# A change to a kernel

A Trainium2 kernel in raw Bass. Each change is traced through the code before it is run; then its result is given, and at the end why.

## The inputs

From the reference program:

~~~python
kernel_name = 'mk_early_fusion_d1_tok_img512_r4_ea23ac'
~~~

The reference program's inputs, by name, type and shape:

~~~text
x: float32 [32, 3, 224, 224]
txt: float32 [32, 77, 128]
L0_tok_w: float32 [128, 768]
L0_tok_b: float32 [128]
L0_attn_w_qkv: float32 [384, 128]
L0_attn_b_qkv: float32 [384]
L0_attn_w_pre: float32 [8, 8]
L0_attn_w_post: float32 [8, 8]
L0_attn_w_out: float32 [128, 128]
L0_attn_b_out: float32 [128]
L0_ffn_Wg: float32 [128, 8]
L0_ffn_W1: float32 [8, 128, 512]
L0_ffn_b1: float32 [8, 512]
L0_ffn_W2: float32 [8, 512, 128]
L0_ffn_b2: float32 [8, 128]
L0_ffn_ln_g: float32 [128]
L0_ffn_ln_b: float32 [128]
L0_ffn_out_g: float32 [128]
L0_ffn_out_b: float32 [128]
~~~

## The kernel

This version passes the check below. Parts that the changes do not touch are left out, as marked.

~~~python
import numpy as np
import concourse.bass as bass
from concourse import mybir
from contextlib import ExitStack
B, C, IMG, P16 = 32, 3, 224, 16
HP = IMG // P16
TXT, D, NH, DH = 77, 128, 8, 16
NE, FH = 8, 512
NPATCH = HP * HP
N = NPATCH + TXT
R = NPATCH // 2
NT = 3
# ... lines 13 to 24 left out
TILES = (2 * B * N + NE * 127) // 128
# ... lines 26 to 29 left out
def early_fusion_kernel(nc, x, txt, w_tok, w_qkvr, b_qkr, b_v, w_pre, w_post, w_out, b_out, w_gate,
# ... lines 31 to 36 left out
    with ctx:
        def sb(name, shape, dt=f32):
            return ctx.enter_context(nc.sbuf_tensor(name, shape, dt))
# ... lines 40 to 47 left out
        wout = sb("wout", [D, D])
        bout = sb("bout", [R, D])
        wgate = sb("wgate", [D, NE])
        w1hi = sb("w1hi", [D, NE * FH], f32r)
        w1lo = sb("w1lo", [D, NE * FH], f32r)
        b1hl = sb("b1hl", [2, NE * FH], f32r)
        w2s = sb("w2s", [128, NE * FC * D])
        b2hl = sb("b2hl", [2, NE * D], f32r)
        lng = sb("lng", [D, 1])
        lnb = sb("lnb", [D, 1])
        outg = sb("outg", [R, D])
        outb = sb("outb", [R, D])
        cosT = sb("cosT", [D, 2, NP])
        idn = sb("idn", [128, 128])
        iot = sb("iot", [R, NE])
        mhalf = sb("mhalf", [R, NT])
        epsT = sb("epsT", [R, NT])
        mone = sb("mone", [R, NT])
        one3 = sb("one3", [R, NT])
        pk = sb("pk", [2, 2])
        one2 = sb("one2", [2, 128])
        ones2 = sb("ones2", [2, 128], f32r)
        cst = sb("cst", [R, 4, NT, NE])
        trf = sb("trf", [R, 2, R])
        trb = sb("trb", [R, 2, R], bf16)
        stage = sb("stage", [128, 2, 2048])
        xt = sb("xt", [KR + 1, HP * IMG])
        H0 = sb("H0", [R, NT, D])
        HB = sb("HB", [R, 2, NT, D])
        bst = sb("bst", [R, NT, 6])
        hold = sb("hold", [R, 1])
        holdp = sb("holdp", [R, 2 + UP])
        mv1 = sb("mv1", [R, NT, 2])
        rs1 = sb("rs1", [R, NT])
        xn = sb("xn", [R, NT, D])
        xnT = sb("xnT", [D, NP])
        xnR = sb("xnR", [D, 128 // RK, RK])
        rc = sb("rc", [D, 2, NP])
        rsn = sb("rsn", [D, 2, NP])
        qT = sb("qT", [D, 2, NP])
        kT = sb("kT", [D, NP])
        khi = sb("khi", [D, 2, NP], f32r)
        klo = sb("klo", [D, 2, NP], f32r)
        QR = 2
        qhi = sb("qhi", [D, QR, NP], f32r)
        qlo = sb("qlo", [D, QR, NP], f32r)
        V = sb("V", [128, FULL + 1, D])
        VP = sb("VP", [128, NH, FULL, D])
        VR = sb("VR", [128, NR, D])
        nmax = sb("nmax", [R, NH * NT])
        esum = sb("esum", [R, NH * NT])
        rsum = sb("rsum", [R, NH * NT])
        E = sb("E", [R, EB, NT, NP])
        ER = sb("ER", [R, NR, NT, 128])
        AT = sb("AT", [128, 2, FULL, NP])
        ATR = sb("ATR", [128, NR, NP])
        oT = sb("oT", [D, NP])
        H1 = sb("H1", [R, NT, D])
        mv2 = sb("mv2", [R, NT, 2])
        nr2 = sb("nr2", [R, 2, NT])
        kept = sb("kept", [R, B, 2, NT])
# ... lines 109 to 114 left out
        gl = sb("gl", [R, NT, NE])
# ... lines 116 to 132 left out
        slf = sb("slf", [R, 2, NT])
# ... lines 134 to 141 left out
        tabf = sb("tabf", [1, 4, TILES])
# ... lines 143 to 172 left out
        names = """tok_weights qkv_weights small_weights w1_loaded w2_loaded b1_loaded setup_gpsimd setup_vector vp_rest
            weights_rounded bias_steps x_loaded txt_loaded kept_h norm_kept rest av_rest tok_ps xnT_ps qk_ps v_ps h0 bn1 bn2 bn3
            stats1 stats2 stats3 rstd1 rstd1_steps xn xnT_sb hb rope qk_sb k_hi k_lo q_hi q_lo vb vp scores_ps
            max exp recip probs probsT_ps probsT_sb av_ps attn_sb proj_ps h1 rstd2 rstd2_steps y2 xhat x2T_ps
            x2T_sb gate_ps gate_sb top8 logit_gap gap_exp conf_steps masks both share_steps routed_cols rank_ps pos_steps pos_read
            slots scat0 scat1 table_steps table_ready tails row0 row1 row2 row3 xT_ps xa x_hi x_lo hidden_ps
            gelu hT_ps hT_sb out_ps out_sb cols place out0 out1 out2 out3 in0 in1 in2 in3 nr3 y3 t3
            rstd3 rstd3_steps carried residual3 c3 fin st0 st1 st2 st3"""
        S = {n: sem(n) for n in names.split()}
# ... lines 182 to 188 left out
        def behind(i, g, lag, has):
            if g < lag:
                return (i - 1, g - lag + NH) if has["res"] else None
# ... lines 192 to 194 left out
        def steps(eng, step):
            def peeled(i):
                step(i, i % 2, dict(attn=i < B, emb=i < B - 1, res=1 <= i <= B, rout=i >= 2, late=i >= 3,
                                     load=i < B - 2))
            every = dict(attn=True, emb=True, res=True, rout=True, late=True, load=True)
# ... lines 200 to 206 left out
        def slots(eng, total, stages, by_expert=()):
# ... lines 208 to 241 left out
        def _(sp):
# ... lines 243 to 252 left out
            def load_txt(b):
                if below(b, 1):
                    sp.wait_ge(S["setup_gpsimd"], 1)
                else:
                    sp.wait_ge(S["xn"], b)
                    sp.wait_ge(S["hb"], b)
# ... lines 259 to 268 left out
            def step(i, par, has):
                if has["load"]:
                    load(i + 2)
                if has["res"]:
# ... lines 273 to 278 left out
            sp.wait_ge(S["table_ready"], 1)
# ... lines 280 to 292 left out
            slots(sp, TILES, [(0, load_tile)])
# ... lines 294 to 305 left out
            def store(k, p):
                sp.wait_ge(S["fin"], k + 1)
                for t in range(NT):
                    n = R if t < 2 else TXT
                    sp.dma_start(out[k, t * R:t * R + n, :], fin[p][0:n, t, :]).then_inc(S[f"st{p}"], 16)
            slots(sp, B, [(3, load_image), (0, store)])
            for u in range(UP):
                sp.wait_ge(S[f"st{u}"], 12 * B)
        @block.gpsimd
        def _(pool):
# ... lines 316 to 319 left out
            g_.memset(mhalf[:], -0.5)
# ... lines 321 to 329 left out
            def norm1(b):
# ... lines 331 to 333 left out
                g_.tensor_tensor(rs1[:], rs1[:], mhalf[:], ALU.pow).then_inc(S["rstd1"], 1)
            def hb(b, par):
                pool.wait_ge(S["h0"], b + 1)
                pool.wait_ge(S["txt_loaded"], 16 * (b + 1))
                if not below(b, 2):
                    pool.wait_ge(S["h1"], b - 1)
                g_.tensor_tensor(HB[:, par], H0[:], bout[:].unsqueeze(1).broadcast_to([R, NT, D]),
                                 ALU.add).then_inc(S["hb"], 1)
            def rope_add(b, par, n):
                pool.wait_ge(S["rope"], 4 * b + 2 * n + 2)
                if n == 0:
                    if not below(b, 2):
                        pool.wait_ge(S["q_lo"], NH * (b - 1))
                    dst = qT[:, par]
                else:
                    if not below(b, 1):
                        pool.wait_ge(S["k_hi"], b)
                        pool.wait_ge(S["k_lo"], b)
                    dst = kT[:]
                g_.tensor_tensor(dst, rc[:, n, :], rsn[:, n, :], ALU.add).then_inc(S["qk_sb"], 1)
# ... lines 354 to 368 left out
                if at == 0 and not below(i, 1):
                    pool.wait_ge(S["probsT_ps"], AC * (i - 1) + (AC // NR) * (r + 1))
                g_.tensor_tensor(ER[:, r, :, at:at + RK], E[:, g % EB, :, FULL * 128:FULL * 128 + RK],
                                 rsum[:, NT * g:NT * g + NT].unsqueeze(2).broadcast_to([R, NT, RK]), ALU.mult
                                 ).then_inc(S["rest"], 1)
            def norm2(b):
                st = S["rstd2_steps"]
                pool.wait_ge(S["stats2"], b + 1)
                g_.tensor_tensor(tv2[:, 0], mv2[:, :, 1], epsT[:], ALU.add).then_inc(st, 1)
                pool.wait_ge(st, 6 * b + 1)
                g_.tensor_tensor(nr2[:, 0], tv2[:, 0], mhalf[:], ALU.pow).then_inc(st, 1)
                pool.wait_ge(st, 6 * b + 2)
                g_.tensor_tensor(nm2[:], mv2[:, :, 0], nr2[:, 0], ALU.mult)
                g_.tensor_tensor(tv2[:, 1], mv2[:, :, 1], nr2[:, 0], ALU.mult).then_inc(st, 1)
                pool.wait_ge(st, 6 * b + 3)
                g_.tensor_tensor(nr2[:, 1], nm2[:], mone[:], ALU.mult).then_inc(S["rstd2"], 1)
                g_.tensor_tensor(tv2[:, 2], tv2[:, 1], nr2[:, 0], ALU.mult).then_inc(st, 1)
                pool.wait_ge(st, 6 * b + 4)
                g_.tensor_tensor(tv2[:, 0], tv2[:, 2], epsT[:], ALU.add).then_inc(st, 1)
                pool.wait_ge(st, 6 * b + 5)
                g_.tensor_tensor(rr2[:], tv2[:, 0], mhalf[:], ALU.pow).then_inc(st, 1)
            def shares(j):
                st = S["share_steps"]
                pool.wait_ge(S["gap_exp"], j + 1)
                g_.tensor_tensor(ed1[:], ed[:], one3[:], ALU.add).then_inc(st, 1)
                pool.wait_ge(st, 5 * j + 1)
# ... lines 395 to 400 stand in the diff
                pool.wait_ge(st, 5 * j + 4)
                g_.tensor_tensor(cm[:].rearrange("p k t e -> p (k t) e"), mk[:].rearrange("p k t e -> p (k t) e"),
                                 cf[:].rearrange("p k t -> p (k t)").unsqueeze(2).broadcast_to([R, 2 * NT, NE]),
                                 ALU.mult)
                g_.tensor_tensor(dd[:], ms[:], tokb[:], ALU.mult).then_inc(st, 1)
            def routed_columns(j, par):
                pool.wait_ge(S["share_steps"], 5 * j + 5)
                pool.wait_ge(S["xhat"], j + 1)
                g_.tensor_tensor(xr[:, par, :, D:D + NE], cm[:, 0], cm[:, 1], ALU.add)
                g_.tensor_tensor(xr[:, par, :, D + NE:ROW], dd[:], mk[:, 1], ALU.add)
                g_.tensor_scalar(tokb[:], tokb[:], 2.0 * N, None, ALU.add).then_inc(S["routed_cols"], 1)
            def scatter(j, par, k):
                if k == 0:
                    pool.wait_ge(S["slots"], j + 1)
                    pool.wait_ge(S["xhat"], j + 1)
                    carry_wait(par)
                for t in range(NT):
                    rows = R if t < 2 else TXT
                    g_.indirect_dma_start(
                        out=routed, out_offset=bass.IndirectOffsetOnAxis(ap=slu[0:rows, par, k, t:t + 1], axis=0),
                        in_=xr[0:rows, par, t, :], in_offset=None).then_inc(S[f"scat{par}"], 16)
            norm1(0)
            hb(0, 0)
            rope_add(0, 0, 0)
            rope_add(0, 0, 1)
            vpost(0, range(4))
            vpost_rest(0, 0)
            def step(i, par, has):
                for g in range(NH):
                    head = behind(i, g, 1, has)
                    if head:
                        rest(*head)
                    if g == 1 and has["late"]:
                        scatter(i - 3, 1 - par, 1)
                    if g == 2:
                        if has["emb"]:
                            norm1(i + 1)
                        if has["attn"]:
                            vpost(i, (4, 5))
                    if g == 3 and has["attn"]:
                        vpost(i, (6, 7))
# ... lines 442 to 461 stand in the diff
            def scatter_out(t, u):
                if not below(t, UP):
                    pool.wait_ge(S["carried"], t - UP + 1)
                pool.wait_ge(S["out_sb"], t + 1)
                pool.wait_ge(S["place"], t + 1)
                carry_wait(2 + u).then_inc(S["carried"], 1)
                g_.indirect_dma_start(
                    out=results.rearrange("n (k d) -> (n k) d", k=2),
                    out_offset=bass.IndirectOffsetOnAxis(ap=du[:, u, :], axis=0), in_=OT[:, u, :], in_offset=None,
                    bounds_check=2 * B * N - 1, oob_is_err=False).then_inc(S[f"out{u}"], 16)
            slots(pool, TILES, [(0, scatter_out)])
            def residual3(k, p):
                pool.wait_ge(S["y3"], k + 1)
                g_.tensor_tensor(H3[p], H3[p], outb[:].unsqueeze(1).broadcast_to([R, NT, D]), ALU.add
                                 ).then_inc(S["residual3"], 1)
            def norm3(k, p):
                pool.wait_ge(S["stats3"], k + 1)
                g_.tensor_tensor(rs3[:, p], mv3[:, p, :, 1], epsT[:], ALU.add).then_inc(S["rstd3_steps"], 1)
                pool.wait_ge(S["rstd3_steps"], k + 1)
                g_.tensor_tensor(rs3[:, p], rs3[:, p], mhalf[:], ALU.pow).then_inc(S["rstd3"], 1)
            slots(pool, B, [(1, residual3), (0, norm3)])
        @block.scalar
        def _(act):
            for a in range(2):
                act.dma_start(stage[:, a, :], w1[:, a * 2048:(a + 1) * 2048]).then_inc(S["w1_loaded"], 16)
            for dst, src in ((w2s, w2), (pk, pick), (tio, tiota), (tailt, tail)):
# ... lines 488 to 556 left out
                    last = nc.scalar.activation(y2[:, t, :], H1[:, t, :], ACT.Identity, bias=nr2[:, 1, t:t + 1],
                                                scale=nr2[:, 0, t:t + 1])
                last.then_inc(S["y2"], 1)
            def xhat(j, par):
                act.wait_ge(S["y2"], j + 1)
                act.wait_ge(S["rstd2_steps"], 6 * j + 6)
                if not below(j, 2):
                    act.wait_ge(S[f"scat{par}"], 48 * (j - par))
                for t in range(NT):
                    last = nc.scalar.activation(xr[:, par, t, 0:D], y2[:, t, :], ACT.Copy, scale=rr2[:, t:t + 1])
                last.then_inc(S["xhat"], 1)
            normedT(0)
            k_hi(0, 0)
            q_hi(0, 0, 0)
            q_hi(0, 0, 1)
            def step(i, par, has):
                for g in range(NH):
                    if has["attn"]:
                        probs(i, g)
                    head = behind(i, g, 2, has)
                    if head:
                        probsT(*head)
                        if head[1] % 4 == 3:
                            restT(head[0], head[1] // 4)
                    if g == 2 and has["res"]:
                        attn_out(i - 1)
                    if g < NH - 2 and has["attn"]:
                        q_hi(i, par, g + 2)
                    if g >= NH - 2 and has["emb"]:
                        q_hi(i + 1, 1 - par, g + 2 - NH)
                    if g == 3 and has["rout"]:
                        act.wait_ge(S["logit_gap"], i - 1)
                        nc.scalar.activation(ed[:], dl[:], ACT.Exp).then_inc(S["gap_exp"], 1)
                    if g == 0 and has["rout"]:
                        x2_T(i - 2)
                    if g == 3 and has["emb"]:
                        normedT(i + 1)
                    if g == 5 and has["res"]:
                        normed2(i - 1)
                    if g == 6 and has["emb"]:
                        k_hi(i + 1, 1 - par)
                    if g == 7 and has["res"]:
                        xhat(i - 1, 1 - par)
            steps(act, step)
            def affine(t, u):
                act.wait_ge(S["xT_ps"], t + 1)
                if not below(t, 2):
                    act.wait_ge(S["x_lo"], t - 1)
                nc.scalar.activation(xa[:, u % 2], PS[:, u % 2, 0:D], ACT.Identity, bias=lnb[:, 0:1],
                                     scale=lng[:, 0:1]).then_inc(S["xa"], 1)
            def gelu(t, u):
                act.wait_ge(S["hidden_ps"], t + 1)
                if not below(t, 2):
                    act.wait_ge(S["hT_ps"], t - 1)
                nc.scalar.activation(hs[:, u % 2], PS[:, 2 + u % 2, :], ACT.Gelu_apprx_tanh).then_inc(S["gelu"], 1)
            def result(t, u):
                act.wait_ge(S["out_ps"], t + 1)
                act.wait_ge(S["cols"], t + 1)
                if not below(t, UP):
                    act.wait_ge(S[f"out{u}"], 4 * (t - u))
                nc.scalar.activation(OT[:, u], PS[:, 6 + u % 2, 0:D], ACT.Copy, scale=cd[:, u, 0:1]
                                     ).then_inc(S["out_sb"], 1)
            slots(act, TILES, [(2, affine), (1, gelu), (-1, result)])
# ... lines 620 to 628 left out
            slots(act, B, [(0, normed3)])
        @block.vector
        def _(dve):
# ... lines 632 to 638 left out
            v.tensor_copy(ones2[:], one2[:]).then_inc(S["setup_vector"], 1)
            dve.wait_ge(S["setup_vector"], 3)
            for a in range(2):
                v.tensor_tensor(w1lo[:, a * 2048:(a + 1) * 2048], stage[:, a, :],
                                w1hi[:, a * 2048:(a + 1) * 2048].bitcast(f32),
                                ALU.subtract).then_inc(S["weights_rounded"], 1)
            dve.wait_ge(S["w2_loaded"], 64)
            tmp = VP[0:2].rearrange("p h t d -> p (h t d)")
            bs = S["bias_steps"]
            for n, (dst, src, loaded) in enumerate(((b1hl[:, 0:2048], stage[0:2, 0], 32),
                                                    (b1hl[:, 2048:4096], stage[0:2, 1], 32),
                                                    (b2hl[:], stage[0:2, 0, 0:NE * D], 48))):
                cols = dst.shape[1]
                dve.wait_ge(S["b1_loaded"], loaded)
                v.tensor_copy(dst, src).then_inc(bs, 1)
                dve.wait_ge(bs, 4 * n + 1)
                v.tensor_tensor(tmp[:, 0:cols], src, dst.bitcast(f32), ALU.subtract).then_inc(bs, 1)
                dve.wait_ge(bs, 4 * n + 2)
                v.tensor_scalar(src, dst.bitcast(f32), pk[:, 0:1], None, ALU.mult).then_inc(bs, 1)
                dve.wait_ge(bs, 4 * n + 3)
                v.scalar_tensor_tensor(dst, tmp[:, 0:cols], pk[:, 1:2], src, ALU.mult, ALU.add).then_inc(bs, 1)
            dve.wait_ge(S["small_weights"], 16 * NSMALL)
            v.tensor_copy(trb[:], trf[:])
            v.tensor_copy(base[:], cst[:, 2, 0, :]).then_inc(S["setup_vector"], 1)
            def stats(src, mv, b, bn, done):
                for t in range(NT):
                    last = v.bn_stats(bst[:, t, :], src[:, t, :])
                last.then_inc(bn, 1)
                dve.wait_ge(bn, b + 1)
                v.tensor_copy(hold[:], bst[:, 0, 0:1])
# ... lines 669 to 675 stand in the diff
                else:
                    dve.wait_ge(S["hb"], b)
                v.tensor_copy(H0[:, 0:2, :], PS[0:R, MA, 0:2 * D].rearrange("p (t d) -> p t d", t=2)
                              ).then_inc(S["h0"], 1)
                dve.wait_ge(S["txt_loaded"], 16 * (b + 1))
                dve.wait_ge(S["h0"], b + 1)
                stats(H0, mv1, b, S["bn1"], S["stats1"])
            def normed(b):
                dve.wait_ge(S["rstd1"], b + 1)
                if not below(b, 1):
                    dve.wait_ge(S["xnT_ps"], b)
                for t in range(NT):
                    last = v.tensor_scalar(xn[:, t, :], H0[:, t, :], mv1[:, t, 0:1], rs1[:, t:t + 1],
                                           ALU.subtract, ALU.mult)
                last.then_inc(S["xn"], 1)
            def rope_mul(b, n):
                for m, (dst, bank) in enumerate(((rc, MA), (rsn, MB))):
                    dve.wait_ge(S["qk_ps"], 4 * b + 2 * n + m + 1)
                    if m == 0 and not below(b, 1):
                        dve.wait_ge(S["qk_sb"], 2 * b - 1 + n)
                    v.scalar_tensor_tensor(dst[:, n, :], PS[:, bank, 0:NP], bqk[:, 2 * n + m:2 * n + m + 1],
                                           cosT[:, m, :], ALU.add, ALU.mult).then_inc(S["rope"], 1)
            def values(b):
                dve.wait_ge(S["v_ps"], b + 1)
                if not below(b, 1):
                    dve.wait_ge(S["vp"], NH * b)
                    dve.wait_ge(S["vp_rest"], NR * b)
                v.tensor_tensor(V[:], PS[:, MA, 0:(FULL + 1) * D].rearrange("p (t d) -> p t d", d=D),
                                bv[:].unsqueeze(1).broadcast_to([128, FULL + 1, D]), ALU.add).then_inc(S["vb"], 1)
            def q_lo(i, par, g):
                dve.wait_ge(S["q_hi"], NH * i + g + 1)
                dve.wait_ge(S["qk_sb"], 2 * i + 1)
                v.scalar_tensor_tensor(qlo[:, g % QR, :], qT[:, par, :], wpre[:, g:g + 1],
                                       qhi[:, g % QR, :].bitcast(f32), ALU.mult, ALU.subtract).then_inc(S["q_lo"], 1)
            def k_lo(b, par):
                dve.wait_ge(S["k_hi"], b + 1)
                v.tensor_tensor(klo[:, par], kT[:], khi[:, par].bitcast(f32), ALU.subtract).then_inc(S["k_lo"], 1)
            def head_probs(i, g):
                dve.wait_ge(S["exp"], NT * (NH * i + g + 1))
                v.reciprocal(rsum[:, NT * g:NT * g + NT], esum[:, NT * g:NT * g + NT]).then_inc(S["recip"], 1)
                dve.wait_ge(S["recip"], NH * i + g + 1)
                for t in range(NT):
                    last = v.tensor_scalar(E[:, g % EB, t, 0:FULL * 128], E[:, g % EB, t, 0:FULL * 128],
                                           rsum[:, NT * g + t:NT * g + t + 1], None, ALU.mult)
                last.then_inc(S["probs"], 1)
            def head_max(i, g):
                for t in range(NT):
                    n = NT * g + t
                    dve.wait_ge(S["scores_ps"], NH * NT * i + n + 1)
                    v.tensor_reduce(nmax[:, n:n + 1], PS[0:R, t, 0:N], AX.X, ALU.max, negate=True
                                    ).then_inc(S["max"], 1)
            def residual(j, par):
                dve.wait_ge(S["proj_ps"], j + 1)
                dve.wait_ge(S["hb"], j + 1)
                if not below(j, 1):
                    dve.wait_ge(S["y2"], j)
                    dve.wait_ge(S["kept_h"], 16 * j)
                v.tensor_tensor(H1[:], PS[0:R, MB, 0:NT * D].rearrange("p (t d) -> p t d", t=NT), HB[:, par],
                                ALU.add).then_inc(S["h1"], 1)
                dve.wait_ge(S["h1"], j + 1)
                stats(H1, mv2, j, S["bn2"], S["stats2"])
            def keep(j):
# ... lines 738 to 747 stand in the diff
                    last = v.max(m8[:, t, :], gl[:, t, :])
                last.then_inc(S["top8"], 1)
                dve.wait_ge(S["top8"], j + 1)
                v.tensor_tensor(dl[:], m8[:, :, 1], m8[:, :, 0], ALU.subtract).then_inc(S["logit_gap"], 1)
                for t in range(NT):
                    last = v.max_index(ix8[:, t, :], m8[:, t, :], gl[:, t, :])
                last.then_inc(S["conf_steps"], 1)
            def experts(j):
                cs = S["conf_steps"]
                dve.wait_ge(cs, 3 * j + 1)
                v.tensor_copy(ixf[:].rearrange("p k t -> p t k"), ix8[:, :, 0:2]).then_inc(cs, 1)
                dve.wait_ge(cs, 3 * j + 2)
                v.tensor_tensor(eq[:].rearrange("p k t e -> p (k t) e"),
                                iot[:].unsqueeze(1).broadcast_to([R, 2 * NT, NE]),
                                ixf[:].rearrange("p k t -> p (k t)").unsqueeze(2).broadcast_to([R, 2 * NT, NE]),
                                ALU.is_equal).then_inc(cs, 1)
                dve.wait_ge(cs, 3 * j + 3)
                v.tensor_tensor(mk[:], eq[:], cst[:, 0:2], ALU.mult).then_inc(S["masks"], 1)
            def places(j, par):
                st = S["pos_steps"]
                dve.wait_ge(S["rank_ps"], j + 1)
                dve.wait_ge(S["routed_cols"], j + 1)
                v.tensor_tensor(ps_[:], PS[0:R, MB, 0:NT * NE].rearrange("p (t e) -> p t e", t=NT),
                                base[:].unsqueeze(1).broadcast_to([R, NT, NE]), ALU.add).then_inc(st, 1)
                dve.wait_ge(st, 3 * j + 1)
                for k in range(2):
                    v.tensor_tensor(sl[:, k], mk[:, k], ps_[:], ALU.mult)
                v.tensor_tensor(base[:], PS[0:R, MB, NT * NE:(NT + 1) * NE], base[:], ALU.add
                                ).then_inc(S["pos_read"], 1)
                dve.wait_ge(S["pos_read"], j + 1)
                v.tensor_reduce(slf[:], sl[:], AX.X, ALU.add).then_inc(st, 1)
                dve.wait_ge(st, 3 * j + 2)
# ... lines 780 to 786 stand in the diff
            values(0)
            k_lo(0, 0)
            q_lo(0, 0, 0)
            def step(i, par, has):
                for g in range(NH):
                    if has["attn"]:
# ... lines 793 to 823 stand in the diff
            done = [0]
            def then(ins):
                done[0] += 1
                ins.then_inc(ts, 1)
                dve.wait_ge(ts, done[0])
            region = cst[0:1, 2, 0, :]
            then(v.tensor_copy(basu[:], base[0:1, :]))
            then(v.tensor_tensor(cnt[:], base[0:1, :], region, ALU.subtract))
            then(v.tensor_scalar(cni[:, 0], cnt[:], 127.0, None, ALU.add))
            then(v.tensor_scalar(cni[:, 1], cni[:, 0], 7, None, ALU.logical_shift_right))
            then(v.tensor_copy(ntl[:], cni[:, 1]))
            then(v.tensor_copy(cum[:, 0:1], ntl[:, 0:1]))
            for e in range(1, NE):
                then(v.tensor_tensor(cum[:, e:e + 1], cum[:, e - 1:e], ntl[:, e:e + 1], ALU.add))
            then(v.tensor_tensor(adr[:, 0], cum[:], ntl[:], ALU.subtract))
            then(v.tensor_scalar(adr[:, 1], adr[:, 0], -128.0, None, ALU.mult))
            then(v.tensor_tensor(adr[:, 2], adr[:, 1], region, ALU.add))
            then(v.tensor_tensor(adr[:, 0, 0:NE - 1], adr[:, 2, 1:NE], adr[:, 2, 0:NE - 1], ALU.subtract))
            L = NE - 1
            then(v.tensor_tensor(cmp_[:], tio[:, 0].unsqueeze(2).broadcast_to([1, TILES, NE]),
                                 cum[:].unsqueeze(1).broadcast_to([1, TILES, NE]), ALU.is_ge))
            then(v.tensor_tensor(cda[:, :, 0:L], cmp_[:, :, 0:L],
                                 adr[:, 0, 0:L].unsqueeze(1).broadcast_to([1, TILES, L]), ALU.mult))
            then(v.tensor_reduce(tabf[:, 0], cmp_[:, :, 0:L], AX.X, ALU.add))
            then(v.tensor_reduce(tabf[:, 1], cda[:, :, 0:L], AX.X, ALU.add))
            then(v.tensor_tensor(tabf[:, 1], tabf[:, 1], tio[:, 1], ALU.add))
            then(v.tensor_scalar(tabf[:, 2], tabf[:, 1], -1.0, float(DUMMY), ALU.mult, ALU.add))
            then(v.tensor_tensor(tabf[:, 3], tabf[:, 2], cmp_[:, :, L], ALU.mult))
            then(v.tensor_tensor(tabf[:, 1], tabf[:, 1], tabf[:, 3], ALU.add))
            then(v.tensor_copy(tab[:, 0], tabf[:, 0]))
            then(v.tensor_copy(tab[:, 1], tabf[:, 1]))
            v.tensor_copy(hold[0:1], tabf[:, 0, 0:1]).then_inc(S["table_ready"], 1)
            def columns(t, u, e):
                dve.wait_ge(S[f"row{u}"], 4 * (t - u) + 16)
                if not below(t, UP):
                    dve.wait_ge(S[f"out{u}"], 4 * (t - u))
                v.tensor_copy(hold[:], mhalf[:, 0:1])
                v.tensor_copy(cd[:, u, :].unsqueeze(2),
                              XB[:, u, D:ROW].rearrange("p (k e) -> p k e", k=2)[:, :, bass.ds(e, 1)]
                              ).then_inc(S["cols"], 1)
                dve.wait_ge(S["cols"], t + 1)
                v.tensor_copy(du[:, u, :], cd[:, u, 1:2]).then_inc(S["place"], 1)
            def split(t, u):
                dve.wait_ge(S["xa"], t + 1)
                if not below(t, 2):
                    dve.wait_ge(S["hidden_ps"], t - 1)
                v.tensor_copy(xhi[:, u % 2], xa[:, u % 2]).then_inc(S["x_hi"], 1)
                dve.wait_ge(S["x_hi"], t + 1)
                v.tensor_tensor(xlo[:, u % 2], xa[:, u % 2], xhi[:, u % 2].bitcast(f32), ALU.subtract
                                ).then_inc(S["x_lo"], 1)
            def hiddenT(t, u):
                dve.wait_ge(S["hT_ps"], t + 1)
                if not below(t, 2):
                    dve.wait_ge(S["out_ps"], t - 1)
                v.tensor_copy(GT[:, u % 2], PS[:, 4 + u % 2, :]).then_inc(S["hT_sb"], 1)
            slots(dve, TILES, [(2, split), (1, columns), (0, hiddenT)], (columns,))
            def stats_back(k, p):
                if not below(k, UP):
                    dve.wait_ge(S["y3"], k - UP + 1)
                v.tensor_copy(nr3[:, p], kept[:, bass.ds(k, 1)].rearrange("p a n t -> p (a n) t")
                              ).then_inc(S["nr3"], 1)
            def sum3(k, p):
                dve.wait_ge(S[f"in{p}"], 16 * (k - p) + 64)
                v.tensor_tensor(T3[p], RES[p][:, :, 0, :], RES[p][:, :, 1, :], ALU.add).then_inc(S["t3"], 1)
                dve.wait_ge(S["y3"], k + 1)
                dve.wait_ge(S["t3"], 2 * k + 1)
# ... lines 890 to 892 left out
            def output(k, p):
# ... lines 894 to 900 left out
                if not below(k, UP):
                    dve.wait_ge(S[f"st{p}"], 12 * (k - p))
# ... lines 903 to 906 left out
            slots(dve, B, [(3, stats_back), (0, sum3), (-1, output)])
        @block.tensor
        def _(pe):
# ... lines 910 to 948 left out
            def scores(i, par, g):
                pe.wait_ge(S["q_lo"], NH * i + g + 1)
                if g == 0:
                    pe.wait_ge(S["k_lo"], i + 1)
# ... lines 953 to 986 left out
            def proj(j):
                pe.wait_ge(S["attn_sb"], j + 1)
                if not below(j, 1):
                    pe.wait_ge(S["gate_sb"], j)
                for t in range(NT):
                    last = mm(PS[0:R, MB, t * D:(t + 1) * D], oT[:, t * R:(t + 1) * R], wout[:], start=True, stop=True)
                last.then_inc(S["proj_ps"], 1)
# ... lines 994 to 1008 left out
            def rank(j, emb):
                pe.wait_ge(S["both"], j + 1)
                if emb:
                    pe.wait_ge(S["rope"], 4 * (j + 4))
                elif below(j, B - 1):
                    pe.wait_ge(S["h1"], j + 2)
                m_, z = msb[:].rearrange("p t e -> p (t e)"), NT * NE
                before, every = trb[:, 0, :], trb[:, 1, :]
                mm(PS[0:R, MB, 0:z], before, m_, start=True, stop=False)
                mm(PS[0:R, MB, NE:z], every, m_[:, 0:2 * NE], start=False, stop=False)
                mm(PS[0:R, MB, 2 * NE:z], every, m_[:, 0:NE], start=False, stop=False)
                for t in range(NT):
                    last = mm(PS[0:R, MB, z:z + NE], every, m_[:, t * NE:(t + 1) * NE], start=False,
                              stop=(t == NT - 1))
                last.then_inc(S["rank_ps"], 1)
            tok(0, 0)
            tok(0, 1)
            pe.wait_ge(S["small_weights"], 16 * NSMALL)
            xn_T(0)
            pe.wait_ge(S["qkv_weights"], 48)
            for n in range(2):
                for m in range(2):
                    qk(0, n, m)
            vproj(0)
            def step(i, par, has):
                emb = has["emb"]
                for g in range(NH):
                    if has["attn"]:
                        scores(i, par, g)
                    if emb:
                        if g < 2:
# ... lines 1040 to 1049 stand in the diff
                    last = behind(i, g, 3, has)
                    if last:
                        weighted(*last)
# ... lines 1053 to 1060 stand in the diff
                        weighted_rest(last[0], last[1] // 4)
                    if g == 0 and has["rout"]:
                        x2T_(i - 2, par)
                    if g == 1 and has["rout"]:
                        gate(i - 2)
            steps(pe, step)
            pe.wait_ge(S["table_ready"], 1)
            pe.wait_ge(S["attn_sb"], B)
            pe.wait_ge(S["bias_steps"], 12)
            def rowsT(t, u):
                pe.wait_ge(S[f"row{u}"], 4 * (t - u) + 16)
                if not below(t, 2):
                    pe.wait_ge(S["xa"], t - 1)
                tr(PS[:, u % 2, 0:D], XB[:, u, 0:D], idn[:]).then_inc(S["xT_ps"], 1)
            def hidden(t, u, e):
                pe.wait_ge(S["x_lo"], t + 1)
                if not below(t, 2):
                    pe.wait_ge(S["gelu"], t - 1)
                cols, o = bass.ds(e * FH, FH), PS[:, 2 + u % 2, :]
                mm(o, xhi[:, u % 2], w1hi[:, cols], start=True, stop=False)
                mm(o, xlo[:, u % 2], w1hi[:, cols], start=False, stop=False)
                mm(o, xhi[:, u % 2], w1lo[:, cols], start=False, stop=False)
                mm(o, ones2[:], b1hl[:, cols], start=False, stop=True).then_inc(S["hidden_ps"], 1)
            def hT(t, u):
                pe.wait_ge(S["gelu"], t + 1)
                if not below(t, 2):
# ... lines 1087 to 1099 left out
            slots(pe, TILES, [(2, rowsT), (1, hidden), (0, hT), (-1, second)], (hidden, second))
# ... lines 1101 to 1166 left out
~~~

## The check

Each version is built for the chip and then run in the instruction-level simulator with its race detector on. The run must end, and the outputs must be finite and agree with the reference within bounds. A version can fail by a data race, a semaphore race, a deadlock, NaN or inf, wrong values, a read of memory that it has not written, or a refusal by the build. The simulator fills memory that was never written with NaN and refuses most reads of bytes that still belong to an earlier tile. The race detector takes semaphore waits and drains, with what follows from them, as order. Queue order serves between TensorE's matmuls and transposes, except in the row-tile case below; on another engine it does not order a compute instruction's write after an earlier compute instruction's read, whatever the distance. It also counts as data races, when nothing orders them, two engines on one PSUM bank and 32-partition quadrant, reads included; two matmuls from different row tiles of one tiling mode into one bank and quadrant; and two Pool instructions in which different Q7 cores both read or both write the same 16 partitions, the cores being counted from each operand's start partition. A wait on an engine's compute instruction covers its earlier compute instructions. Most reads of SBUF or PSUM bytes last written under another tensor's name are refused, padding included.

## Change 1, to the kernel above

~~~diff
--- before.py
+++ after.py
@@ -395,6 +395,8 @@
                 g_.tensor_tensor(cf[:, 0, :], ed1[:], mone[:], ALU.pow).then_inc(st, 1)
                 pool.wait_ge(st, 5 * j + 2)
                 g_.tensor_tensor(cf[:, 1, :], ed[:], cf[:, 0, :], ALU.mult).then_inc(st, 1)
+            def both_masks(j):
+                st = S["share_steps"]
                 pool.wait_ge(S["masks"], j + 1)
                 g_.tensor_tensor(msb[:], mk[:, 0], mk[:, 1], ALU.add).then_inc(S["both"], 1)
                 g_.tensor_tensor(ms[:], mk[:, 0], mk[:, 1], ALU.add).then_inc(st, 1)
@@ -442,20 +444,23 @@
                         vpost_rest(i, 1)
                     if g == 0 and has["late"]:
                         scatter(i - 3, 1 - par, 0)
-                    if g == 4 and has["rout"]:
-                        shares(i - 2)
                     if g == 4 and has["res"]:
                         norm2(i - 1)
-                    if g == 5 and has["emb"]:
-                        rope_add(i + 1, 1 - par, 0)
-                    if g == 6 and has["emb"]:
-                        rope_add(i + 1, 1 - par, 1)
-                        hb(i + 1, 1 - par)
-                    if g == 6 and has["rout"]:
-                        routed_columns(i - 2, par)
+                    if g == 5:
+                        if has["emb"]:
+                            rope_add(i + 1, 1 - par, 0)
+                        if has["rout"]:
+                            shares(i - 2)
+                    if g == 6:
+                        if has["emb"]:
+                            rope_add(i + 1, 1 - par, 1)
+                        if has["rout"]:
+                            both_masks(i - 2)
+                            routed_columns(i - 2, par)
                     if g == 7 and has["emb"]:
                         vpost(i + 1, range(4))
                         vpost_rest(i + 1, 0)
+                        hb(i + 1, 1 - par)
             steps(pool, step)
             scatter(B - 1, 1, 0)
             scatter(B - 1, 1, 1)
@@ -669,7 +674,7 @@
                 for t in range(NT):
                     last = v.bn_aggr(mv[:, t, :], bst[:, t, :])
                 last.then_inc(done, 1)
-            def tokens(b):
+            def token_stats(b):
                 dve.wait_ge(S["tok_ps"], b + 1)
                 if below(b, 1):
                     dve.wait_ge(S["setup_gpsimd"], 4)
@@ -738,10 +743,11 @@
                 dve.wait_ge(S["rstd2"], j + 1)
                 v.tensor_copy(kept[:, bass.ds(j, 1)].rearrange("p a n t -> p (a n) t"), nr2[:]
                               ).then_inc(S["norm_kept"], 1)
-            def top(j):
+            def logits(j):
                 dve.wait_ge(S["gate_ps"], j + 1)
                 v.tensor_copy(gl[:], PS[0:R, MB, 0:NT * NE].rearrange("p (t e) -> p t e", t=NT)
                               ).then_inc(S["gate_sb"], 1)
+            def top(j):
                 dve.wait_ge(S["gate_sb"], j + 1)
                 v.tensor_copy(hold[:], gl[:, 0, 0:1])
                 for t in range(NT):
@@ -780,7 +786,7 @@
                 v.tensor_copy(slu[:, par], slf[:]).then_inc(st, 1)
                 dve.wait_ge(st, 3 * j + 3)
                 v.tensor_copy(hold[:], slf[:, 0, 0:1]).then_inc(S["slots"], 1)
-            tokens(0)
+            token_stats(0)
             normed(0)
             rope_mul(0, 0)
             rope_mul(0, 1)
@@ -793,31 +799,33 @@
                         head_max(i, g)
                         if g < NH - 1:
                             q_lo(i, par, g + 1)
+                    if g == 7 and has["emb"]:
+                        k_lo(i + 1, 1 - par)
+                        q_lo(i + 1, 1 - par, 0)
                     head = behind(i, g, 1, has)
                     if head:
                         head_probs(*head)
-                    if g == 0 and has["rout"]:
-                        keep(i - 2)
-                    if g == 1 and has["emb"]:
-                        tokens(i + 1)
-                    if g == 2:
-                        if has["emb"]:
+                    if has["emb"]:
+                        if g == 1:
+                            token_stats(i + 1)
+                        if g == 2:
                             normed(i + 1)
-                        if has["rout"]:
-                            top(i - 2)
+                        if g in (4, 5):
+                            rope_mul(i + 1, g - 4)
+                        if g == 6:
+                            values(i + 1)
                     if g == 3 and has["res"]:
                         residual(i - 1, 1 - par)
-                    if g in (4, 5) and has["emb"]:
-                        rope_mul(i + 1, g - 4)
-                    if g == 6 and has["emb"]:
-                        values(i + 1)
-                    if g == 3 and has["rout"]:
-                        experts(i - 2)
-                    if g == 7:
-                        if has["emb"]:
-                            k_lo(i + 1, 1 - par)
-                            q_lo(i + 1, 1 - par, 0)
-                        if has["rout"]:
+                    if has["rout"]:
+                        if g == 0:
+                            keep(i - 2)
+                        if g == 2:
+                            logits(i - 2)
+                        if g == 4:
+                            top(i - 2)
+                        if g == 6:
+                            experts(i - 2)
+                        if g == 7:
                             places(i - 2, par)
             steps(dve, step)
             ts = S["table_steps"]
@@ -1040,10 +1048,6 @@
                             tok(i + 1, g)
                         if g == 6:
                             vproj(i + 1)
-                    if g == 7 and has["rout"]:
-                        rank(i - 2, emb)
-                    if g == 3 and has["res"]:
-                        proj(i - 1)
                     head = behind(i, g, 2, has)
                     if head:
                         probs_T(*head)
@@ -1053,8 +1057,12 @@
                     if g in (4, 5) and emb:
                         qk(i + 1, g - 4, 0)
                         qk(i + 1, g - 4, 1)
+                    if g == 3 and has["res"]:
+                        proj(i - 1)
                     if g == 3 and emb:
                         xn_T(i + 1)
+                    if g == 7 and has["rout"]:
+                        rank(i - 2, emb)
                     if head and head[1] % 4 == 3:
                         rest_T(head[0], head[1] // 4)
                     if last and last[1] % 4 == 3:
~~~

### Trace

1. Hunks in order.
- Pool `shares`: the mask sums split off into `both_masks(j)` (`mk`, `msb`, `ms`; waits `masks`, increments `both` and `share_steps`).
- Pool step: `shares` goes from g=4 to g=5, after `rope_add(i+1, ., 0)`. `both_masks` runs at g=6 before `routed_columns`. `hb` goes from g=6 to the end of g=7.
- DVE: `tokens` is renamed `token_stats` at its definition and both calls.
- DVE `top`: its PSUM copy (bank `MB` to `gl`, `gate_sb`) becomes `logits(j)`.
- DVE step: `k_lo`/`q_lo` for the next image precede `head_probs` at g=7. `logits` stays at g=2, `top` goes from g=2 to g=4 after `rope_mul`, and `experts` from g=3 to g=6 after `values`.
- PE step: `rank` goes behind `probs_T` and `weighted`. `proj` also moves later within g=3, but still before `xn_T`.

2. Pool mask split. `share_steps` still gets five increments per j: `ed1`, two on `cf`, then `ms` in `both_masks`, then `dd`. The wait `5 * j + 4` follows the `ms` increment and is now the last wait of `both_masks`. `routed_columns` waits for `5 * j + 5`. For j=0 the sequence is 1, 2, 3, 4, 5, so the counts agree. `st` is defined again in the new function, so no name is lost.

3. `hb` moved. Does anything need `hb(i+1)` before the Pool reaches the end of g=7?
- At step 0, `token_stats(1)` waits `hb` >= 1, met by `hb(0, 0)` in the prologue. `hb(1)` is issued at step 0, g=7.
- `token_stats(2)`, at step 1 g=1, waits `hb` >= 2, and so is ordered after that read of `H0`.
- `residual(1)` runs at step 2 g=3 and waits `hb` >= 2. `load_txt(2)` on the sync queue waits `hb` >= 2 too, and its data is wanted at step 1, g=1 or later.
- `HB[:, par]` is rewritten only after `h1` >= b - 1.

No wait points forward here. The move costs time only.

4. PE moves. `proj(i-1)` writes bank `MB` and waits `gate_sb` >= j, here i-1, which is `logits(i-2)`'s increment. `logits` still runs at DVE g=2, and PE `gate(i-2)` at g=1, so that wait is met. `rank(j)` waits `both` >= j+1 and, with `emb`, `rope` >= 4(j+4). With j = i-2 that is 4(i+2), all four products of image i+1, made at DVE g=4 and g=5. Before `rank`, PE g=7 now runs `probs_T` for head 5, which needs `head_probs` of head 5 from DVE g=6. DVE g=6 issues that ahead of `experts`, and DVE reaches `places` (which waits `rank_ps`) only at g=7. The bodies of `probs_T` and `weighted` are left out. From the printed lines no cycle shows here.

5. `gl` now lives from g=2 to g=4. Could the next `logits` overwrite it while `max_index` reads? `max_index` increments `conf_steps`, and `experts` waits `3 * j + 1` at g=6 of the same step, before the next step's `logits`. That orders the write after the read.

6. `top` moved: who waits on `logit_gap`? The scalar queue has, at g=3,
`act.wait_ge(S["logit_gap"], i - 1)` followed by the `Exp` into `ed`. The diff does not touch it. The producer is `top(i-2)`, now at DVE g=4. The question is whether anything DVE must pass before the end of its g=4 depends on ACT work placed after that wait.

7. DVE's path up to `top` in step i=2, the first step with `rout` (j=0), where `emb` is also true.
- g=3: `head_max(2, 3)`, `q_lo(2, ., 4)`, `head_probs(2, 2)`, `residual(1, .)`. ACT issues `q_hi(2, ., 4)` at its own g=2, so it is available.
- g=4: `head_max(2, 4)` needs the scores of head 4. Those reuse banks `t` of head 3, whose exponentials ACT makes in `probs(2, 3)`, first in ACT g=3 and ahead of the wait. `q_lo(2, ., 5)` needs `q_hi(2, ., 5)`, issued at ACT g=3, also ahead of the wait. `head_probs(2, 3)` needs `exp` of head 3, also ahead.
- Then the `emb` group: `if g in (4, 5): rope_mul(i + 1, g - 4)`, that is `rope_mul(3, 0)`. It waits `qk_ps` >= 4·3 + 0 + 0 + 1 = 13.
- Only after that comes `if g == 4: top(i - 2)`.

So `top(0)` stands behind the wait for `qk_ps` 13.

8. Who makes `qk_ps` 13? PE at g=4 calls `qk(i + 1, g - 4, 0)`, i.e. `qk(3, 0, 0)`. Its body is left out. Its input is the transposed normalised image: PE `xn_T(3)` at g=3 puts it into PSUM, and ACT `normedT(3)` evacuates it. Matmul operands come from SBUF, and the Trainium skill says TensorE has no PSUM read port, so `qk` needs the copy in `xnT`. The semaphore list has `xnT_ps xnT_sb qk_ps` in that order, and the prologues match: `xn_T(0)` then `qk(0, n, m)` on PE, `normedT(0)` on ACT. The guard itself is unseen, yet without it `qk` would race with `normedT` in the passing kernel, so that `qk` waits for `normedT` is a sound reading.

9. Where does ACT issue `normedT(3)`? In `step`, the order for g=3 is: `probs`, `probsT`, `q_hi`, then
`if g == 3 and has["rout"]:` with the `logit_gap` wait and `Exp`, then the g=0 line, then
`if g == 3 and has["emb"]: normedT(i + 1)`.
`normedT(3)` is therefore behind `logit_gap` >= 1 on the same in-order queue.

10. The chain closes on itself in step 2:
- ACT holds at `logit_gap` >= 1, before `normedT(3)`;
- `logit_gap` 1 comes from DVE `top(0)`, behind `rope_mul(3, 0)`;
- `rope_mul(3, 0)` holds at `qk_ps` >= 13;
- `qk(3, 0, 0)` needs `xnT` of image 3 from `normedT(3)`.

Before the change, `top` ran at DVE g=2, ahead of `rope_mul` at g=4, and `normed(3)`, which `top` followed, depended on no later ACT work. The cycle is new. Steps 0 and 1 escape because `rout` is false, and the steps 2 to 30 all have it.

11. Remaining places. Pool `shares` at g=5 follows `rope_add(i+1, ., 0)`, which waits `rope`; in step 2 that stalls as well, as a victim. `experts` at g=6 supplies `masks` to `both_masks` at Pool g=6 and would have been in time. The renamed function has no stale call in the printed lines. No new operand or allocation appears.

12. Weighing. The counts of `share_steps`, `conf_steps` and `pos_steps` hold, and the `hb` and `gl` lifetimes stay ordered. The fault is the four-link wait among ACT, DVE and PE at step 2, independent of timing and met before any later step. Its one unseen link is the wait in `qk`. The forecast is that the run stops with the engines waiting on each other.

Verdict before the run: it deadlocks (chance of passing: 4 in 100).

### Result

The version deadlocked.

~~~text
DeadlockException: Deadlock detected!
simulate(): machine quiescent with 14 timeline(s) still parked — deadlock:
  Core 0: DVE waits for PE, PE waits for ACT, ACT waits for DVE.
  The program has branches, so an instruction said to be still to come may never run.
  Core 0: DVE is stuck at I-4606 (EventSemaphore, just before kernel.py:701): qk_ps (Sem119) is 12 and must be >= 13. PE I-7715 (Matmult, kernel.py:949) would add 1, but PE is stuck at it; 19 more instructions would add to it.
  Core 0: PE is stuck at I-7715 (Matmult, kernel.py:949): xnT_sb (Sem131) is 3 and must be >= 4. ACT I-2570 (TensorCopy, kernel.py:545) would add 1, but comes 3 instructions after I-2566, where ACT is stuck; 4 more instructions would add to it.
  Core 0: ACT is stuck at I-2566 (Activation, kernel.py:594): logit_gap (Sem161) is 0 and must be >= 1. DVE I-4616 (TensorTensor, kernel.py:757) would add 1, but comes 7 instructions after I-4606, where DVE is stuck; 7 more instructions would add to it.
  Core 0: PL is stuck at I-1127 (EventSemaphore, just before kernel.py:371): recip (Sem144) is 20 and must be >= 21. DVE I-4630 (Reciprocal, kernel.py:720) would add 1, but comes 16 instructions after I-4606, where DVE is stuck; 43 more instructions would add to it.
  Core 0: SP is stuck at I-121 (DMACopy, kernel.py:259): hb (Sem132) is 3 and must be >= 4. PL I-1172 (TensorTensor, kern
~~~

## Trying a fix

Step 10 of the trace found this ring: DVE lacks `qk_ps` 13, PE lacks `xnT_sb` 4, ACT lacks `logit_gap` 1. The message confirms step 8's unseen wait. ACT's `Exp` must follow `top` to g=4, behind `normedT`, which leaves DVE's new order whole.

~~~diff
--- before.py
+++ after.py
@@ -590,5 +590,5 @@
                     if g >= NH - 2 and has["emb"]:
                         q_hi(i + 1, 1 - par, g + 2 - NH)
-                    if g == 3 and has["rout"]:
+                    if g == 4 and has["rout"]:
                         act.wait_ge(S["logit_gap"], i - 1)
                         nc.scalar.activation(ed[:], dl[:], ACT.Exp).then_inc(S["gap_exp"], 1)
~~~

`normedT(3)` is now issued before ACT waits for `logit_gap`, so `qk`, `rope_mul` and `top(0)` can proceed. Pool `shares` needs `gap_exp` only at g=5. No count changes; `dl` and `ed` stay ordered across steps because `places` waits for `routed_cols`, which follows `shares`. The remaining risk is a second fault in the moved `rank`, `proj` or `hb`, whose neighbours include left-out bodies. The printed waits show none, so a pass is likely. Chance of passing: 88 in 100.

The patched version failed with a data race.

~~~text
RaceCondition: Single-core race (core 0)
WRITE(hold) without proper synchronization with prior op WRITE(hold) which is DVE instruction #3468, but this WRITE is only synchronized with DVE instructions through #3467.
Prior Instruction I-5948 : DVE TensorCopy wait:S[bn2]>=32 out=[dt.float32@hold_set:[[1, 98], [1, 1]]] in=[dt.float32@bst_set:[[18, 98], [1, 1]]] 
Current Instruction I-5953 : DVE TensorCopy wait:S[gate_sb]>=31 out=[dt.float32@hold_set:[[1, 98], [1, 1]]] in=[dt.float32@gl_set:[[24, 98], [1, 1]]] 
~~~

### A second try, on top of the first

The first fault is gone; the run reaches step 32, where a second fault of the change shows. I-5948 is the `hold` copy of `stats` in `residual(31)`, since its wait is `bn2` 32; I-5953 is the `hold` copy of `top(30)`, with `gate_sb` 31. That `gate_sb` increment was made at g=2, before `residual` at g=3, so DVE is covered only through #3467. In earlier steps `head_probs` for head 3, at g=4, waits for a new `recip`, which covers the `stats` copy. Step 32 has no attention, so moving `top` from g=2 to g=4 left nothing between. A repair can supply a completion wait later than the copy. `stats2` is incremented by the last `bn_aggr`, behind it, and reads i after `residual(i - 1)`. Step 33 has no `residual`; its `logits` increment covers older `hold` writes.

~~~diff
--- before.py
+++ after.py
@@ -823,4 +823,6 @@
                             logits(i - 2)
                         if g == 4:
+                            if has["res"]:
+                                dve.wait_ge(S["stats2"], i)
                             top(i - 2)
                         if g == 6:
~~~

After `residual(i - 1)` the count of `stats2` is exactly i, made by DVE itself, so the wait cannot deadlock, and the next increment comes a step later behind it. It covers the `hold` copy before `top` writes. No increment is added. Later `hold` writes are separated by the `conf_steps` and `pos_steps` waits. The remaining risk is another uncovered hazard in steps 32 or 33, or in the left-out bodies; a pass is likely. Chance of passing: 90 in 100.

The patched version passed the check.

The run confirms both patches together: no deadlock and no reported race in `hold`; the patched version was not run on a chip. The second patch cures the missing order. Where `head_probs` runs, its `recip` wait already covers `stats`, so the new wait adds order in step 32 alone. All of the change stays, with `Exp` one g later. A wait for `done` >= b + 1 at the end of `stats` would also do, on this reading. The first try looked for the remaining risk in `rank`, `proj` and `hb`; it lay in the moved `top`. The second try derives the cover through #3467 from the `gate_sb` increment, but that increment covers nothing behind g=2. By the order of the lines, the cover comes from the `bn2` wait, whose increment is on the last `bn_stats`, directly ahead of the `hold` copy. That `behind` gives no head at g=4 of step 32 rests on left-out lines; the race report agrees with it. No hunk was tested alone.

## Why change 1 failed

The first rule: each engine meets its waits in program order, so a wait must not stand ahead of work that the producer of its count needs. This comes from the in-order queues of the code. In the passing kernel `top(i - 2)` ran at DVE g=2, ahead of `rope_mul`, so the early ACT wait was harmless.

The second rule, from the race detector: two DVE writes of the same bytes need between them a completion wait that covers the first, or an explicit drain. In the passing kernel the `gate_sb` increment stood inside `top`, directly before the `hold` copy, and waiting for it covered every earlier DVE write. `logits` keeps that increment at g=2, while `top` went behind `residual`, so the same wait no longer covers the copy in `stats`.

A chip would hang in the first fault too: no timing satisfies these waits, and the Trainium skill's hang guide names unsatisfiable semaphore waits as a cause (not run). No printed line reads `hold`, so on the printed lines the second fault changes no output: the second patch supplies the order that the race detector asks for, and only the first patch removes a fault that would stop a chip.

The trace in hindsight. Steps 7 to 10 decided the deadlock. Step 8 rested on a left-out body for the `qk` wait; the message settles that inference. One of its supports is false: the semaphore list does not have "`xnT_ps xnT_sb qk_ps` in that order". It reads `xnT_ps qk_ps`, and `xnT_sb` comes much later, after `xn`. The order of names in that list is no evidence of a wait in any case.

Step 11 is false in one detail: "`rope_add(i+1, ., 0)`, which waits `rope`; in step 2 that stalls as well". The Pool stops earlier, on `recip`, at 20 of 21, the count of head 4 of image 2 (8·2 + 5). That is likely the `rest` call that opens g=5, before `rope_add`; its wait line is left out.

Step 5 followed `gl` across the split of `top` but not `hold`, which `stats` and `top` both write. Step 12 names the deadlock as the fault; the run of the first patch shows a second one, in step 32, where `has["attn"]` is false and `head_probs` no longer stands between the two writes.

The recounted 4(i+2) for `rank`, five `share_steps` and steps 2 to 30 hold.

To carry over. When a producer moves later in one engine's step, find every engine that waits on its semaphore, and check that nothing the producer's new predecessors need is issued behind that wait. Then check the scratch tensors that the moved code shares with its new predecessors, in the first and last steps too, where other calls drop out and take their waits with them.
